# Splitting one quarter of the adjacency conversion between the Scalar and Vector engines in the packing phase

A Trainium2 kernel in raw Bass, reviewed for correctness before it was run.

## The reference

~~~python
import numpy as np
import jax
import jax.numpy as jnp
def _softmax(x, axis=-1):
    return jax.nn.softmax(x, axis=axis)
def _gelu(x):
    return jax.nn.gelu(x, approximate=True)
def _silu(x):
    return jax.nn.silu(x)
def _sigmoid(x):
    return jax.nn.sigmoid(x)
def _layernorm(x, axis=-1, eps=1e-05):
    m = jnp.mean(x, axis=axis, keepdims=True)
    v = jnp.var(x, axis=axis, keepdims=True)
    return (x - m) / jnp.sqrt(v + eps)
def _scatter_add(tgt, idx, src, axis=0):
    return tgt.at[idx].add(src)
def _segment_sum(src, seg, n):
    return jax.ops.segment_sum(src, seg, n)
kernel_name = 'mk_adj_preln_d2_adj_r2_c1e627'
def setup_inputs(seed: int=0):
    np.random.seed(seed)
    _w = jnp.asarray
    def _rec_inputs():
        import jax
        import jax.numpy as jnp
        _gk = jax.random.key(seed)
        x = -0.000929 + 1 * jax.random.normal(jax.random.fold_in(_gk, 1), (8192, 128), jnp.float32)
        _w = (1.0 + jnp.arange(8192, dtype=jnp.float32)) ** (-0.5)
        _w = _w / _w.mean()
        _pij = jnp.clip(0.000244141 * _w[:, None] * _w[None, :], 0.0, 1.0)
        _a = jax.random.uniform(jax.random.fold_in(_gk, 2), (8192, 8192)) < _pij
        adj = _a.astype(jnp.int32)
        return (x, adj)
    x, adj = _rec_inputs()
    def _L0_gnn_setup():
        import jax, jax.numpy as jnp
        import numpy as np
        NEG_INF = -1000000000.0
        key = jax.random.key(seed)
        k1, k2, k3, k4 = jax.random.split(key, 4)
        N, Fin, Fout = (4096, 128, 128)
        h = jax.random.normal(k1, (N, Fin), dtype=jnp.float32)
        adj = jax.random.randint(k2, (N, N), 0, 2, dtype=jnp.int32)
        W = jax.random.normal(k3, (Fin, Fout), dtype=jnp.float32) * (1.0 / np.sqrt(Fin))
        a = jax.random.normal(k4, (2 * Fout,), dtype=jnp.float32) * (1.0 / np.sqrt(2 * Fout))
        return {'h': h, 'adj': adj, 'W': W, 'a': a}
    _L0_gnn_all = _L0_gnn_setup()
    _L0_gnn_in = {k: v for k, v in _L0_gnn_all.items() if k in ('W', 'a')}
    del _L0_gnn_all
    def _L1_gnn_setup():
        import jax, jax.numpy as jnp
        import numpy as np
        N = 4096
        D_IN = 128
        D_OUT = 128
        ALPHA = 0.2
        NEG = -9000000000000000.0
        key = jax.random.key(seed)
        k1, k2, k3, k4 = jax.random.split(key, 4)
        input = jax.random.normal(k1, (N, D_IN), dtype=jnp.float32)
        adj = jax.random.randint(k2, (N, N), 0, 2, dtype=jnp.int32)
        lim_w = 1.414 * np.sqrt(6.0 / (D_IN + D_OUT))
        W = jax.random.uniform(k3, (D_IN, D_OUT), jnp.float32, -lim_w, lim_w)
        lim_a = 1.414 * np.sqrt(6.0 / (2 * D_OUT + 1))
        a = jax.random.uniform(k4, (2 * D_OUT, 1), jnp.float32, -lim_a, lim_a)
        return {'input': input, 'adj': adj, 'W': W, 'a': a}
    _L1_gnn_all = _L1_gnn_setup()
    _L1_gnn_in = {k: v for k, v in _L1_gnn_all.items() if k in ('W', 'a')}
    del _L1_gnn_all
    return {'x': x, 'adj': adj, 'L0_gnn_W': _L0_gnn_in['W'], 'L0_gnn_a': _L0_gnn_in['a'], 'L1_gnn_W': _L1_gnn_in['W'], 'L1_gnn_a': _L1_gnn_in['a']}
def reference(x, adj, L0_gnn_W, L0_gnn_a, L1_gnn_W, L1_gnn_a):
    import jax
    import jax.numpy as jnp
    def _L0_gnn_ref(h, adj, W, a):
        import jax, jax.numpy as jnp
        import numpy as np
        NEG_INF = -1000000000.0
        Fout = W.shape[1]
        Wh = h @ W
        a1, a2 = (a[:Fout], a[Fout:])
        s_key = Wh @ a1
        s_qry = Wh @ a2
        e = jax.nn.leaky_relu(s_qry[:, None] + s_key[None, :], negative_slope=0.2)
        scores = jnp.where(adj > 0, e, jnp.float32(NEG_INF))
        attention = jax.nn.softmax(scores, axis=1)
        h_prime = attention @ Wh
        return jax.nn.elu(h_prime)
    def _L1_gnn_ref(input, adj, W, a):
        import jax, jax.numpy as jnp
        import numpy as np
        N = 4096
        D_IN = 128
        D_OUT = 128
        ALPHA = 0.2
        NEG = -9000000000000000.0
        h = input @ W
        a1 = a[:D_OUT, 0]
        a2 = a[D_OUT:, 0]
        e = (h @ a1)[:, None] + (h @ a2)[None, :]
        e = jnp.where(e > 0, e, ALPHA * e)
        e = jnp.where(adj > 0, e, NEG)
        attention = jax.nn.softmax(e, axis=1)
        h_prime = attention @ h
        return jax.nn.elu(h_prime)
    h = jnp.maximum(_layernorm(x, axis=-1), 0.0)
    x = x + _L0_gnn_ref(h, adj, L0_gnn_W, L0_gnn_a)
    h = jnp.maximum(_layernorm(x, axis=-1), 0.0)
    x = x + _L1_gnn_ref(h, adj, L1_gnn_W, L1_gnn_a)
    return x
_drawn_inputs = setup_inputs
def setup_inputs(seed=0):
    import zlib
    import numpy as np
    out = dict(_drawn_inputs(seed))
    spreads = {}
    factors = {}
    for name, (base, spread) in spreads.items():
        noise = np.random.default_rng([zlib.crc32(name.encode()), seed]).standard_normal(out[name].shape)
        drawn = base * np.exp(spread * noise) if base else spread * noise
        out[name] = jnp.asarray(drawn.astype(out[name].dtype))
    for name, factor in factors.items():
        out[name] = (out[name] * factor).astype(out[name].dtype)
    return out
~~~

## The kernel before

This version passed the check below.

Parts that the change does not touch are left out, as marked.

~~~python
from contextlib import ExitStack
import numpy as np
import concourse.bass as bass
from concourse import mybir
from concourse.alu_op_type import AluOpType as ALU
ACT = mybir.ActivationFunctionType
AX = mybir.AxisListType
F32 = mybir.dt.float32
BF16 = mybir.dt.bfloat16
I32 = mybir.dt.int32
U16 = mybir.dt.uint16
P = 128
WORD = 16
NW = P // WORD
FIND = 8
DEAL = 6
OPENING = ((1, 16), (2, 8), (3, 5), (2, 8), (4, 3), (4, 3))
Q, SLIM = 4, 2
CELLS = 16
RING = 4
CH = 4
EPS = 1e-5
ALPHA = 0.2
MASKED = -1e30
FLOOR = -1e28
BLOCK_CODE = 1 << WORD
CONSTANTS = 7
class Chain:
    def __init__(self, eng, sem):
        self.eng, self.sem, self.n = eng, sem, 0
    def done(self, ins):
        ins.then_inc(self.sem, 1)
        self.n += 1
    def wait(self):
        self.eng.wait_ge(self.sem, self.n)
    def link(self, ins):
        self.done(ins)
        self.wait()
    def restart(self):
        if self.n:
            self.wait()
            self.eng.sem_clear(self.sem)
            self.n = 0
def gat_two_layers(nc, x, adj, W0, a0, W1, a1, ident_c, code_c, bitmask_c, block_c, lane_c, iota_c, before_c, out):
    N, F = x.shape
    T = N // P
    T2 = T // 2
    NC2 = T // CH // 2
    LD = 4
    LW = N // LD
    LB = LW // P
    VW = F + 3
    QC, KC, ONE = F, F + 1, F + 2
    VS = VW + 1
    opening = [o for k, o in enumerate(OPENING) if sum(n for n, _ in OPENING[:k + 1]) <= T]
    first_alike = sum(n for n, _ in opening)
    NO = len(opening)
    NP = NO + (T - first_alike) // Q
    SL = max(-(-T // g) * g for g in [SLIM, DEAL] + [g for _, g in opening])
    PW = NW + 1
    NG = -(-T // SLIM)
    table = nc.dram_tensor("value_table", [N, VS], F32, kind="Internal").ap()
    x1 = nc.dram_tensor("x_between_layers", [N, F], F32, kind="Internal").ap()
    layer_in, layer_out = [x, x1], [x1, out]
    with ExitStack() as ctx:
        def sb(name, shape, dt=F32):
            return ctx.enter_context(nc.sbuf_tensor(name, shape, dt))
        def sem(name):
            return ctx.enter_context(nc.semaphore(name))
        def sem2(name):
            return [sem(f"{name}{i}") for i in range(2)]
        ident = sb("ident", [P, P])
        ones = sb("ones", [P, P])
        code_f = sb("code_f", [P, NW])
        code = sb("code", [P, NW], BF16)
        bitmask = sb("bitmask", [P, P], U16)
        blockcode = sb("blockcode", [P, T])
        lane = sb("lane", [P, 1])
        iota = sb("iota", [P, P])
        lanes_before = sb("lanes_before", [P, P])
        Wx = [sb(f"Wx{l}", [P, F + 2]) for l in range(2)]
        acol = [sb(f"acol{l}", [P, 2]) for l in range(2)]
        WT = sb("WT", [P, P])
        xin = sb("xin", [P, 2, CH, F])
        stat = sb("stat", [P, 2, 4, CH])
        hrow = sb("hrow", [P, 2, CH, F])
        vrow = sb("vrow", [P, 2, CH, VS])
        vsum = sb("vsum", [P, CH, VS])
        qcol = sb("qcol", [P, T])
        sumrep = sb("sumrep", [P, VS])
        gathered = sb("gathered", [P, max(RING * CELLS * VS, LD * LW)])
        rows = gathered[:, 0:RING * CELLS * VS].rearrange("p (r c w) -> p r c w", r=RING, c=CELLS)
        adj_in = gathered[:, 0:LD * LW].bitcast(I32).rearrange("p (k n) -> p k n", k=LD)
        occ = sb("occ", [P, T])
        occ01 = sb("occ01", [P, T])
        base = sb("base", [P, T])
        cnt = sb("cnt", [P, 2])
        top = sb("top", [P, NW, FIND])
# ... lines 99 to 127 left out
        gsum = scratch[0:1, 3 * FIND * P:]
        a01 = pr[:, :, :].rearrange("p b c -> p (b c)")[:, 0:N // 2].bitcast(BF16).rearrange("p (k n) -> p k n", k=LD)
        hT = pr[:, :, 0:CH * P]
        kr = sb("kr", [P, 2, Q, P])
# ... lines 132 to 144 left out
        obuf = sb("obuf", [P, 2, Q, F])
        ps = ctx.enter_context(nc.psum_tensor("ps", [P, 8, 512], F32))
        kT = [ps[:, b, :].rearrange("p (t i) -> p t i", t=Q) for b in range(2)]
        mrep = kT
        qrep = [ps[:, 2 + b, :].rearrange("p (t i) -> p t i", t=Q) for b in range(2)]
        prod = [ps[:, 4 + 2 * b:6 + 2 * b, :].rearrange("p k (t w) -> p (k t) w", t=Q // 2)[:, :, 0:VW] for b in range(2)]
        s_const, s_memset, s_W, s_init = sem("s_const"), sem("s_memset"), sem("s_W"), sem("s_init")
        s_wt, s_wts, s_wa, s_was = sem("s_wt"), sem("s_wts"), sem("s_wa"), sem("s_was")
        s_cen, s_var, s_std = sem2("s_cen"), sem2("s_var"), sem2("s_std")
        s_xin, s_h, s_hT, s_hTs = sem2("s_xin"), sem2("s_h"), sem2("s_hT"), sem2("s_hTs")
        s_wh, s_vrow, s_q, s_vs, s_tab = sem2("s_wh"), sem2("s_vrow"), sem2("s_q"), sem2("s_vs"), sem2("s_tab")
        s_sum, s_sumrep = sem("s_sum"), sem("s_sumrep")
        s_adj = [sem(f"s_adj{i}") for i in range(LD)]
        s_conv = [sem(f"s_conv{i}") for i in range(LD)]
        s_pack = [sem(f"s_pack{i}") for i in range(LD)]
        s_code, s_cntT, s_occ, s_cnt = sem2("s_code"), sem2("s_cntT"), sem("s_occ"), sem("s_cnt")
        s_relu, s_place, s_dist, s_lane, s_items, s_dealt = sem("s_relu"), sem("s_place"), sem("s_dist"), sem("s_lane"), sem("s_items"), sem("s_dealt")
        s_slots, s_packed = sem("s_slots"), sem("s_packed")
        s_idx, s_rows, s_zq = [[sem(f"{n}{r}") for r in range(RING)] for n in ("s_idx", "s_rows", "s_zq")]
        s_kr, s_kT, s_mb, s_mrep = [[sem(f"{n}{r}") for r in range(RING)] for n in ("s_kr", "s_kT", "s_mb", "s_mrep")]
        s_d, s_p, s_pv, s_fall, s_corr = [[sem(f"{n}{r}") for r in range(RING)] for n in ("s_d", "s_p", "s_pv", "s_fall", "s_corr")]
        s_qb, s_qrep, s_hmin, s_em, s_fin = sem("s_qb"), sem("s_qrep"), sem("s_hmin"), sem("s_em"), sem("s_fin")
        s_xres, s_out = sem2("s_xres"), sem2("s_out")
        s_held = sem("s_held")
        s_vchain, s_gchain = sem("s_vchain"), sem("s_gchain")
        class Tiles:
            def __init__(self, p):
                if isinstance(p, int) and p < NO:
                    self.first, (self.n, self.G) = sum(n for n, _ in opening[:p]), opening[p]
                else:
                    self.first, self.n, self.G = p * Q - (NO * Q - first_alike), Q, SLIM
            def cells(self, flat):
                return flat[:, 0:self.n * self.G * P].rearrange("p (t s i) -> p t s i", t=self.n, s=self.G)
        def each_set(eng, body):
            p = 0
            while p < NP:
                rounds = (NP - 2 - p) // RING if p > NO else 0
                if rounds < 1:
                    body(p, Tiles(p), p % RING, p % 2)
                    p += 1
                    continue
                with eng.Fori(0, rounds) as j:
                    for i in range(p, p + RING):
                        body(j * RING + i, Tiles(j * RING + i), i % RING, i % 2)
                p += rounds * RING
        def half(p):
            return p // 2
        def registers(eng, name, start):
            regs = [eng.alloc_register(f"{name}{r}") for r in range(RING)]
            for r in regs:
                eng.reg_mov(r, start)
            return regs
        def chunk(dram, c):
            return dram[bass.ds(c * (CH * P), CH * P), :].rearrange("(q p) f -> p q f", p=P)
        def credit(eng, *sems):
            for s in sems:
                eng.sem_inc(s, 1)
        def hold(eng, s, value):
            eng.wait_ge(s, value)
            eng.sem_inc(s_held, 1)
        block = ctx.enter_context(nc.Block())
        @block.sync
        def _(sp):
            for dst, src in ((ident, ident_c), (code_f, code_c), (bitmask, bitmask_c), (blockcode, block_c),
                             (lane, lane_c), (iota, iota_c), (lanes_before, before_c)):
                sp.dma_start(dst[:, :], src).then_inc(s_const, 16)
            for l, (W, a) in enumerate(((W0, a0), (W1, a1))):
                sp.dma_start(Wx[l][:, 0:F], W).then_inc(s_W, 16)
                with nc.allow_non_contiguous_dma(reason="256 numbers"):
                    sp.dma_start(acol[l][:, :], a.rearrange("(s p) -> p s", p=P)).then_inc(s_W, 16)
            def load_x(layer):
                with sp.Fori(0, NC2) as cc:
                    for b in range(2):
                        sp.wait_ge(s_cen[b], layer * NC2 + cc + 1)
                        sp.dma_start(xin[:, b], chunk(layer_in[layer], 2 * cc + b)).then_inc(s_xin[b], 16)
            def load_adj():
                with sp.Fori(0, T2) as tt:
                    for b in range(2):
                        t = 2 * tt + b
                        for k in range(LD):
                            sp.wait_ge(s_conv[k], t + 1)
                            sp.dma_start(adj_in[:, k], adj[bass.ds(t * P, P), k * LW:(k + 1) * LW]).then_inc(s_adj[k], 16)
            def rows_of(dram, S):
                return dram[bass.ds(S.first * P, S.n * P), :].rearrange("(t i) f -> i t f", t=S.n)
            def residual_and_store(layer):
                def store(p, b):
                    sp.wait_ge(s_fin, layer * NP + p + 3)
                    S = Tiles(p)
                    sp.dma_start(rows_of(layer_out[layer], S), obuf[:, b, 0:S.n]).then_inc(s_out[b], 16)
                def body(p, S, r, b):
                    sp.wait_ge(s_fin, layer * NP + p + 1)
                    sp.dma_start(xres[:, b, 0:S.n], rows_of(layer_in[layer], S)).then_inc(s_xres[b], 16)
                    if isinstance(p, int) and p == 0:
                        return
                    store(p - 1, 1 - b)
                each_set(sp, body)
                store(NP - 1, 1)
                for b in range(2):
                    sp.wait_ge(s_out[b], 16 * (NP // 2) * (layer + 1))
            load_x(0)
            load_adj()
            residual_and_store(0)
            load_x(1)
            residual_and_store(1)
        @block.gpsimd
        def _(pool):
            chain = Chain(pool, s_gchain)
            unit = registers(pool, "pool_unit", 1)
            def sum_values(layer):
                chain.link(pool.memset(vsum[:, :, :], 0.0))
                chain.restart()
                with pool.Fori(0, NC2) as cc:
                    for b in range(2):
                        pool.wait_ge(s_vrow[b], layer * NC2 + cc + 2)
                        ins = pool.tensor_tensor(vsum[:, :, 0:VW], vsum[:, :, 0:VW], vrow[:, b, :, 0:VW], ALU.add)
                        chain.link(ins)
                        pool.sem_inc(s_vs[b], 1)
                    chain.restart()
            def gather(layer):
                for b in range(2):
                    pool.wait_ge(s_tab[b], 16 * NC2 * (layer + 1))
                def gather_group(S, r, g):
                    u = pool.snap(unit[r])
                    hold(pool, s_pv[r], u)
                    c = S.n * S.G
                    pool.tensor_copy(idxs[:, r, 0:c].rearrange("p (t s) -> p t s", t=S.n),
                                     idx[:, bass.ds(S.first, S.n), bass.ds(g * S.G, S.G)]).then_inc(s_idx[r], 1)
                    n = [pool.value_load(nslots[0:1, bass.ds(S.first + i, 1)], min_val=1, max_val=T) for i in range(S.n)]
# ... lines 273 to 299 left out
        def _(act):
            unit = registers(act, "act_unit", 1)
            landed = registers(act, "act_landed", 0)
            def project(layer):
# ... lines 304 to 314 left out
                def values(cc, b):
                    c = layer * NC2 + cc
                    if isinstance(c, int):
                        if c:
                            act.wait_ge(s_tab[b], 16 * c)
                    else:
                        with act.If(c > 0):
                            hold(act, s_tab[b], 16 * c)
# ... lines 323 to 343 left out
            def attend(layer):
# ... lines 345 to 375 left out
                    act.wait_ge(s_qrep, layer * NP + p + 1)
                    score(p, S, r, b, 0)
                    if not (isinstance(p, int) and p == NP - 1):
                        spread_query(Tiles(p + 1), 1 - b)
                def elu_exponential(p, S, b):
                    act.wait_ge(s_hmin, layer * NP + p + 1)
                    act.activation(hmin[:, b, 0:S.n], hmin[:, b, 0:S.n], ACT.Exp).then_inc(s_em, 1)
                def body(p, S, r, b):
                    if isinstance(p, int) and p == 0:
                        spread_query(S, 0)
                        first_score(p, S, r, b)
                        return
                    r1, b1, S1 = (r - 1) % RING, 1 - b, Tiles(p - 1)
                    if T <= S1.G:
                        first_score(p, S, r, b)
                        exponentials(S1, r1, b1)
                        elu_exponential(p - 1, S1, b1)
                        return
                    n = act.value_load(npair[0:1, bass.ds(p - 1, 1)], min_val=1, max_val=T)
                    with act.If(n > S1.G):
                        exponentials(S1, r1, b1)
                        later_groups(p - 1, S1, r1, b1, n)
                        first_score(p, S, r, b)
                    with act.Else():
                        first_score(p, S, r, b)
                        exponentials(S1, r1, b1)
                    elu_exponential(p - 1, S1, b1)
                each_set(act, body)
                r, b, S = (NP - 1) % RING, (NP - 1) % 2, Tiles(NP - 1)
                exponentials(S, r, b)
                if T > S.G:
                    n = act.value_load(npair[0:1, NP - 1:NP], min_val=1, max_val=T)
                    with act.If(n > S.G):
                        later_groups(NP - 1, S, r, b, n)
                elu_exponential(NP - 1, S, b)
            def pack():
                def lanes(t):
                    act.wait_ge(s_place, t + 1)
                    for s in range(FIND):
                        ins = act.activation(lane_dist[:, s, :], iota[:, :], ACT.Abs, bias=less_lane[:, s:s + 1])
                    ins.then_inc(s_dist, 1)
                    act.wait_ge(s_dist, t + 1)
                    act.activation(at_lane[:, :, :], lane_dist[:, :, :], ACT.Relu, bias=1.0, scale=-1.0).then_inc(s_lane, 1)
                def count(t, b):
                    act.wait_ge(s_occ, t + 1)
                    act.activation(occ01[:, :], occ[:, :], ACT.Sign, accum_out=cnt[:, b:b + 1]).then_inc(s_cnt, 1)
                def convert(t):
                    act.wait_ge(s_adj[1], 16 * (t + 1))
                    act.wait_ge(s_pack[1], t + 1)
                    act.activation(a01[:, 1, :], adj_in[:, 1, :], ACT.Relu).then_inc(s_relu, 1)
                    act.wait_ge(s_relu, t + 1)
                    act.activation(a01[:, 1, :], a01[:, 1, :], ACT.Sign).then_inc(s_conv[1], 1)
                convert(0)
                count(0, 0)
                convert(1)
                lanes(0)
                with act.Fori(0, T2 - 1) as j:
                    for i in (2, 3):
                        count(2 * j + i - 1, (i - 1) % 2)
                        convert(2 * j + i)
                        lanes(2 * j + i - 1)
                count(T - 1, 1)
                lanes(T - 1)
            credit(act, *s_hTs, *s_vrow, *s_q)
            project(0)
            pack()
            act.wait_ge(s_packed, 1)
            attend(0)
            project(1)
            attend(1)
        @block.vector
        def _(dve):
            chain = Chain(dve, s_vchain)
            unit = registers(dve, "dve_unit", 1)
            def init():
                dve.memset(ones[:, :], 1.0).then_inc(s_memset, 1)
                chain.done(dve.memset(vrow[:, :, :, VW - 1:VS], 1.0))
                chain.done(dve.memset(acc[:, :, :, :], 0.0))
                dve.wait_ge(s_const, 16 * CONSTANTS)
                chain.link(dve.tensor_copy(code[:, :], code_f[:, :]))
                dve.sem_inc(s_init, 1)
                for l in range(2):
                    dve.wait_ge(s_wt, l + 1)
                    dve.tensor_copy(WT[:, :], ps[:, 0, 0:P]).then_inc(s_wts, 1)
                    dve.wait_ge(s_wa, l + 1)
                    qh = 1 - l
                    dve.tensor_copy(Wx[l][:, F:F + 1], ps[:, 1, qh:qh + 1]).then_inc(s_was, 1)
                    dve.tensor_copy(Wx[l][:, F + 1:F + 2], ps[:, 1, 1 - qh:2 - qh]).then_inc(s_was, 1)
                chain.restart()
            def layernorm(layer):
                def centre(cc, b):
                    c = layer * NC2 + cc
                    xb, cb = xin[:, b], cen[:, b]
                    total, mean = stat[:, b, 3, :], stat[:, b, 0, :]
                    dve.wait_ge(s_h[b], c + 1)
                    dve.wait_ge(s_xin[b], 16 * (c + 1))
                    chain.link(dve.tensor_reduce(total, xb, AX.X, ALU.add))
                    chain.link(dve.tensor_scalar(mean, total, 1.0 / F, None, ALU.mult))
                    dve.tensor_tensor(cb, xb, stat[:, b, 0, :, None].to_broadcast([P, CH, F]), ALU.subtract).then_inc(s_cen[b], 1)
                def scale(cc, b):
# ... lines 476 to 520 left out
            def dealt_at(e):
                return dealt[:, bass.ds(e * DEAL, DEAL), :]
            dealt_ps = ps[:, 4, 0:DEAL * PW].rearrange("p (s w) -> p s w", s=DEAL)
            def keep_dealt(t, e):
                chain.done(dve.tensor_scalar(words[:, bass.ds(t, 1), bass.ds(e * DEAL, DEAL), :].rearrange("p t s w -> p (t s) w"),
                                             dealt_at(e)[:, :, 0:NW], -1.0, float(2 ** WORD - 1), ALU.mult, ALU.add))
                chain.done(dve.tensor_copy(idx[:, bass.ds(t, 1), bass.ds(e * DEAL, DEAL)].rearrange("p t s -> p (t s)"),
                                           dealt_at(e)[:, :, NW]))
            def next_deal():
                chain.link(dve.tensor_scalar(to_slot[:, :], to_slot[:, :], -float(DEAL), None, ALU.add))
            def further_deals(t, b):
                n = dve.value_load(load[0:1, bass.ds(t, 1)], min_val=0, max_val=2 * T)
                chain.restart()
                with dve.If(n > FIND):
                    rounds = (dve.value_load(nfind[0:1, bass.ds(t, 1)], min_val=0, max_val=T) + FIND - 1) // FIND
                    deals = (dve.value_load(nslots[0:1, bass.ds(t, 1)], min_val=1, max_val=T) + DEAL - 1) // DEAL
                    with dve.If(deals > 1):
                        with dve.Fori(1, deals) as e:
                            next_deal()
                            send_items()
                            take_dealt()
                            chain.link(dve.tensor_copy(dealt_at(e), dealt_ps))
                            chain.restart()
                    if T > FIND:
                        with dve.If(rounds > 1):
                            with dve.Fori(1, rounds):
                                for w in range(NW):
                                    chain.done(dve.match_replace(codes[:, b, w, :], top[:, w, :], codes[:, b, w, :], 0.0))
                                more = cnt[:, b:b + 1]
                                chain.done(dve.tensor_scalar(more, more, -float(FIND), None, ALU.add))
                                chain.done(dve.tensor_scalar(rank[:, :], rank[:, :], float(FIND), None, ALU.add))
                                chain.wait()
                                places(b)
                                dve.tensor_tensor(at_lane[:, :, :], to_lane[:, :, None].to_broadcast([P, FIND, P]),
                                                  iota[:, None, :].to_broadcast([P, FIND, P]), ALU.is_equal).then_inc(s_lane, 1)
                                find(b)
                                chain.restart()
                                with dve.Fori(0, deals) as e:
                                    send_items()
                                    take_dealt()
                                    chain.done(dve.tensor_tensor(dealt_at(e), dealt_at(e), dealt_ps, ALU.add))
                                    next_deal()
                                    chain.restart()
                    with dve.If(deals > 1):
                        with dve.Fori(1, deals) as e:
                            keep_dealt(t, e)
                            chain.restart()
            def pack():
                def convert(t, k):
                    dve.wait_ge(s_adj[k], 16 * (t + 1))
                    dve.wait_ge(s_pack[k], t + 1)
                    dve.tensor_scalar(a01[:, k, :], adj_in[:, k, :], 0.0, None, ALU.is_gt).then_inc(s_conv[k], 1)
                def count_slots(t, b):
                    pc = ps[:, 2 + b, :]
                    dve.wait_ge(s_cntT[b], half(t) + 1)
                    with nc.allow_low_precision(reason="small whole numbers"):
                        chain.done(dve.tensor_reduce(nfind[0:1, bass.ds(t, 1)], pc[0:1, 0:P], AX.X, ALU.max))
                    chain.done(dve.tensor_scalar(total[:, 0:1], pc[0:1, P + 1:P + 2], float(P - 1), None, ALU.add))
                    chain.done(dve.tensor_copy(rank[:, :], pc[:, P:P + 1]))
                    chain.wait()
                    chain.link(dve.tensor_scalar(total[:, 1:2], total[:, 0:1], P.bit_length() - 1, None, ALU.logical_shift_right))
                    chain.link(dve.tensor_scalar(nslots[0:1, bass.ds(t, 1)], total[:, 1:2], 1.0, None, ALU.max))
                    chain.done(dve.scalar_tensor_tensor(load[0:1, bass.ds(t, 1)], total[:, 1:2], float(FIND - DEAL), nfind[0:1, bass.ds(t, 1)],
                                                        ALU.add, ALU.max))
                def keep_slots(t, b):
                    take_dealt()
                    chain.link(dve.tensor_copy(dealt_at(0), dealt_ps))
                    if T > min(FIND, DEAL):
                        further_deals(t, b)
                    keep_dealt(t, 0)
                def body(t, b, before, after):
                    pk = ps[:, 1 - b, 0:T * NW]
                    if after:
                        convert(t, 0)
                    if before:
                        for k in range(LD):
                            dve.wait_ge(s_pack[k], t + 1)
                        if not isinstance(t, int) or t > 1:
                            dve.wait_ge(s_cnt, t - 1)
                        dve.tensor_reduce(occ[:, :], pk.rearrange("p (c w) -> p c w", w=NW), AX.X, ALU.max).then_inc(s_occ, 1)
                        dve.wait_ge(s_occ, t)
                    if before:
                        chain.done(dve.scalar_tensor_tensor(base[:, :], occ[:, :], 0.0, blockcode[:, :], ALU.is_gt, ALU.mult))
                        chain.wait()
                        dve.tensor_tensor(codes[:, 1 - b], pk.rearrange("p (c w) -> p w c", w=NW),
                                          base[:, None, :].to_broadcast([P, NW, T]), ALU.add).then_inc(s_code[1 - b], 1)
                    if after:
                        convert(t, 2)
                    if before:
                        hold(dve, s_code[1 - b], half(t - 1) + 2)
                        if not (isinstance(t, int) and t == 1):
                            keep_slots(t - 2, b)
                        count_slots(t - 1, 1 - b)
                        places(1 - b)
                        dve.sem_inc(s_place, 1)
                        find(1 - b)
                        chain.wait()
                        send_items()
                    if after:
                        convert(t, 3)
                    chain.restart()
                body(0, 0, False, True)
# ... lines 623 to 627 left out
                keep_slots(T - 1, 1)
                alike = [(first_alike, T, NO, Q, SLIM)] if NP > NO else []
                for t0, t1, p0, n, G in [(Tiles(p).first, Tiles(p).first + Tiles(p).n, p, Tiles(p).n, Tiles(p).G)
                                         for p in range(NO)] + alike:
# ... lines 632 to 645 left out
            def attend(layer):
# ... lines 647 to 659 left out
                def row_max(S, r, b, first):
# ... lines 661 to 664 left out
                    if first:
                        dve.memset(corr[:, b], 0.0).then_inc(s_fall[r], 1)
                        chain.link(dve.tensor_scalar(run, found[:, b, 0:S.n], FLOOR, None, ALU.max))
                    else:
                        chain.link(dve.tensor_tensor(new, found[:, b, 0:S.n], run, ALU.max))
                        dve.tensor_tensor(m_fall[:, b, 0:S.n], run, new, ALU.subtract).then_inc(s_fall[r], 1)
# ... lines 671 to 710 left out
                def body(p, S, r, b):
                    r1, b1, later = (r - 1) % RING, 1 - b, not (isinstance(p, int) and p == 0)
                    S1 = Tiles(p - 1) if later else None
                    mask_and_max(p, S, r, b, 0)
                    if later:
# ... lines 716 to 731 left out
                S = Tiles(NP - 1)
                normalise(S, (NP - 1) % RING, (NP - 1) % 2)
                add_residual(NP - 1, S, (NP - 1) % 2)
                chain.restart()
            credit(dve, *s_h, *s_cen, *s_conv, *s_code, s_fin, s_fin)
            init()
            layernorm(0)
# ... lines 739 to 746 left out
        def _(pe):
# ... lines 748 to 751 left out
                pe.wait_ge(s_memset, 1)
                pe.wait_ge(s_W, 16 * 4)
                for l in range(2):
                    if l:
                        pe.wait_ge(s_was, 2 * l)
                    pe.transpose(ps[:, 0, 0:P], Wx[l][:, 0:F], ident[:, :]).then_inc(s_wt, 1)
                    pe.wait_ge(s_wts, l + 1)
                    pe.matmul(ps[:, 1, 0:2], WT[:, :], acol[l][:, :], start=True, stop=True).then_inc(s_wa, 1)
                pe.wait_ge(s_was, 4)
            def project(layer):
                def transposes(cc, b):
                    c = layer * NC2 + cc
                    pe.wait_ge(s_h[b], c + 2)
                    pe.wait_ge(s_hTs[b], c + 1)
                    for q in range(CH):
                        ins = pe.transpose(ps[:, b, q * P:(q + 1) * P], hrow[:, b, q, :], ident[:, :])
                    ins.then_inc(s_hT[b], 1)
                def products(cc, b):
                    c = layer * NC2 + cc
                    pe.wait_ge(s_hTs[b], c + 2)
                    pe.wait_ge(s_vrow[b], c + 1)
                    for q in range(CH):
                        ins = pe.matmul(ps[:, 2 + 2 * b + q // 2, (q % 2) * 256:(q % 2) * 256 + F + 2],
                                        hT[:, b, q * P:(q + 1) * P], Wx[layer][:, :], start=True, stop=True)
                    ins.then_inc(s_wh[b], 1)
                transposes(0, 0)
                with pe.Fori(0, NC2 - 1) as cc:
                    transposes(cc, 1)
                    products(cc, 0)
                    transposes(cc + 1, 0)
                    products(cc, 1)
                transposes(NC2 - 1, 1)
                products(NC2 - 1, 0)
                products(NC2 - 1, 1)
                for b in range(2):
                    pe.wait_ge(s_vs[b], NC2 * (layer + 1) + 1)
                for q in range(CH):
                    ins = pe.matmul(ps[:, 7, 0:VW], ones[:, :], vsum[:, q, 0:VW], start=(q == 0), stop=(q == CH - 1))
                ins.then_inc(s_sum, 1)
                pe.wait_ge(s_sumrep, layer + 1)
            def pack():
                def words_of(t, b):
                    third = not isinstance(t, int) or t > 1
                    if third:
                        deal_out()
                    pe.wait_ge(s_code[b], half(t) + 1)
                    for k in range(LD):
                        pe.wait_ge(s_conv[k], t + 2)
                        for c in range(LB):
                            at = (k * LB + c) * NW
                            ins = pe.matmul(ps[:, b, at:at + NW], a01[:, k, c * P:(c + 1) * P], code[:, :],
                                            start=True, stop=True)
                        ins.then_inc(s_pack[k], 1)
                        if k == 0 and (third or t == 1):
                            counts_of(t - 1, 1 - b)
                        if k == 0 and third:
                            further_deals(t - 2)
                def counts_of(t, b):
                    pe.wait_ge(s_cnt, t + 1)
                    n = cnt[:, b:b + 1]
                    pe.transpose(ps[0:1, 2 + b, 0:P], n, ident[:, :])
                    pe.matmul(ps[:, 2 + b, P:P + 1], lanes_before[:, :], n, start=True, stop=True)
                    pe.matmul(ps[0:1, 2 + b, P + 1:P + 2], n, ones[:, 0:1], start=True, stop=True).then_inc(s_cntT[b], 1)
                def deal_out():
                    d, u = pe.snap(deal), pe.snap(turn)
                    pe.wait_ge(s_items, d)
                    pe.wait_ge(s_lane, u)
                    for s in range(FIND):
                        ins = pe.matmul(ps[:, 4, 0:DEAL * PW], at_lane[:, s, :], items[:, s].rearrange("p d w -> p (d w)"),
                                        start=(s == 0), stop=(s == FIND - 1))
                    ins.then_inc(s_dealt, 1)
                    pe.reg_add(deal, deal, 1)
                def further_deals(t):
                    if T <= min(FIND, DEAL):
                        pe.reg_add(turn, turn, 1)
                        return
                    n = pe.value_load(load[0:1, bass.ds(t, 1)], min_val=0, max_val=2 * T)
                    with pe.If(n > FIND):
                        rounds = (pe.value_load(nfind[0:1, bass.ds(t, 1)], min_val=0, max_val=T) + FIND - 1) // FIND
                        deals = (pe.value_load(nslots[0:1, bass.ds(t, 1)], min_val=1, max_val=T) + DEAL - 1) // DEAL
                        with pe.If(deals > 1):
                            with pe.Fori(1, deals):
                                deal_out()
                        pe.reg_add(turn, turn, 1)
                        if T > FIND:
                            with pe.If(rounds > 1):
                                with pe.Fori(1, rounds):
                                    with pe.Fori(0, deals):
                                        deal_out()
                                    pe.reg_add(turn, turn, 1)
                    with pe.Else():
                        pe.reg_add(turn, turn, 1)
                words_of(0, 0)
                words_of(1, 1)
                with pe.Fori(0, T2 - 1) as j:
# ... lines 847 to 853 left out
            def attend(layer):
# ... lines 855 to 888 left out
                each_set(pe, body)
            credit(pe, *s_hT, *s_pack, *s_pv)
            weights()
            project(0)
# ... lines 893 to 896 left out
def kernel(x, adj, L0_gnn_W, L0_gnn_a, L1_gnn_W, L1_gnn_a):
# ... lines 898 to 900 left out
    T = x.shape[0] // P
# ... lines 902 to 916 left out
    args = [nc.dram_tensor(k, a.shape, mybir.dt.from_np(a.dtype), kind="ExternalInput").ap() for k, a in arrays.items()]
    out = nc.dram_tensor("out_x", x.shape, F32, kind="ExternalOutput").ap()
    gat_two_layers(nc, *args, out)
    return run_bass_kernel_spmd(nc, [arrays], core_ids=[0]).results[0]["out_x"]
~~~

## The change

The packing phase turns each 128-row tile of the int32 adjacency into a bf16 0/1 matrix, in four column quarters of `LW` columns. The Vector engine used to convert quarters 0, 2 and 3 and the Scalar engine quarter 1. This version evens the load: quarter `SHARED = 2` is cut in half, with Vector taking the lower columns and Scalar the upper ones. Both engines then increment `s_conv[2]`, and the helper `converted(k, tiles)` gives the loader and the Tensor engine the matching count.

~~~diff
--- before.py
+++ after.py
@@ -47,8 +47,9 @@
     T2 = T // 2
     NC2 = T // CH // 2
     LD = 4
     LW = N // LD
+    SHARED = 2
     LB = LW // P
     VW = F + 3
     QC, KC, ONE = F, F + 1, F + 2
     VS = VW + 1
@@ -188,8 +189,10 @@
                         body(j * RING + i, Tiles(j * RING + i), i % RING, i % 2)
                 p += rounds * RING
         def half(p):
             return p // 2
+        def converted(k, tiles):
+            return (2 if k == SHARED else 1) * tiles + 1
         def registers(eng, name, start):
             regs = [eng.alloc_register(f"{name}{r}") for r in range(RING)]
             for r in regs:
                 eng.reg_mov(r, start)
@@ -221,9 +224,9 @@
                 with sp.Fori(0, T2) as tt:
                     for b in range(2):
                         t = 2 * tt + b
                         for k in range(LD):
-                            sp.wait_ge(s_conv[k], t + 1)
+                            sp.wait_ge(s_conv[k], converted(k, t))
                             sp.dma_start(adj_in[:, k], adj[bass.ds(t * P, P), k * LW:(k + 1) * LW]).then_inc(s_adj[k], 16)
             def rows_of(dram, S):
                 return dram[bass.ds(S.first * P, S.n * P), :].rearrange("(t i) f -> i t f", t=S.n)
             def residual_and_store(layer):
@@ -419,14 +422,14 @@
                 def count(t, b):
                     act.wait_ge(s_occ, t + 1)
                     act.activation(occ01[:, :], occ[:, :], ACT.Sign, accum_out=cnt[:, b:b + 1]).then_inc(s_cnt, 1)
                 def convert(t):
-                    act.wait_ge(s_adj[1], 16 * (t + 1))
-                    act.wait_ge(s_pack[1], t + 1)
-                    act.activation(a01[:, 1, :], adj_in[:, 1, :], ACT.Relu).then_inc(s_relu, 1)
-                    act.wait_ge(s_relu, t + 1)
-                    act.activation(a01[:, 1, :], a01[:, 1, :], ACT.Sign).then_inc(s_conv[1], 1)
-                convert(0)
+                    for i, (k, part) in enumerate(((1, slice(0, LW)), (SHARED, slice(LW // 2, LW)))):
+                        act.wait_ge(s_adj[k], 16 * (t + 1))
+                        act.wait_ge(s_pack[k], t + 1)
+                        act.activation(a01[:, k, part], adj_in[:, k, part], ACT.Relu).then_inc(s_relu, 1)
+                        act.wait_ge(s_relu, 2 * t + i + 1)
+                        act.activation(a01[:, k, part], a01[:, k, part], ACT.Sign).then_inc(s_conv[k], 1)
                 count(0, 0)
                 convert(1)
                 lanes(0)
                 with act.Fori(0, T2 - 1) as j:
@@ -568,9 +571,10 @@
             def pack():
                 def convert(t, k):
                     dve.wait_ge(s_adj[k], 16 * (t + 1))
                     dve.wait_ge(s_pack[k], t + 1)
-                    dve.tensor_scalar(a01[:, k, :], adj_in[:, k, :], 0.0, None, ALU.is_gt).then_inc(s_conv[k], 1)
+                    part = slice(0, LW // 2 if k == SHARED else LW)
+                    dve.tensor_scalar(a01[:, k, part], adj_in[:, k, part], 0.0, None, ALU.is_gt).then_inc(s_conv[k], 1)
                 def count_slots(t, b):
                     pc = ps[:, 2 + b, :]
                     dve.wait_ge(s_cntT[b], half(t) + 1)
                     with nc.allow_low_precision(reason="small whole numbers"):
@@ -795,9 +799,9 @@
                     if third:
                         deal_out()
                     pe.wait_ge(s_code[b], half(t) + 1)
                     for k in range(LD):
-                        pe.wait_ge(s_conv[k], t + 2)
+                        pe.wait_ge(s_conv[k], converted(k, t + 1))
                         for c in range(LB):
                             at = (k * LB + c) * NW
                             ins = pe.matmul(ps[:, b, at:at + NW], a01[:, k, c * P:(c + 1) * P], code[:, :],
                                             start=True, stop=True)
~~~

## The check

The check is the build for the chip, then a run in the instruction-level simulator with its race detector on. The run must end, and the outputs must be finite and agree with the reference within bounds. The ways it can end:

A. it passes
B. a data race: two accesses to the same memory (SBUF, PSUM or DRAM) that nothing orders, a PSUM bank conflict among them
C. a semaphore race: a wait that different increments can meet, or an increment or clear that is not ordered with a wait and can change what the wait sees
D. deadlock or hang: instructions wait on each other for ever, whether the build finds the cycle, the simulator stops, or the run times out
E. NaN or inf turns up in an output or on the way
F. wrong values: finite, but they differ from the reference by more than the check allows
G. a read of memory that was never written or still holds another tile's data, or an access out of bounds
H. the build refuses the kernel: no space, an operand or instruction that the hardware rules do not allow, or a check of the builder such as low-precision accumulation
I. the chip stops the program with an error

## The review, before the run

Sizes: N = 8192, so T = 64, `LW` = 2048 and `LB` = 16. Quarter 2 splits into columns 0:1024 on Vector and 1024:2048 on Scalar.

**Halves of `a01[:, 2]`.** The two slices are disjoint and cover the quarter. Both engines wait for `s_adj[k]` at `16 * (t + 1)` before reading and for `s_pack[k]` at `t + 1` before overwriting. Safe.

**`s_conv[2]` with two producers.** The credit gives 1, and each tile should add 2. Waits sit only at odd totals, `(2 if k == SHARED else 1) * tiles + 1`, so each needs both halves. Neither engine can run a tile ahead. Its next `s_adj[2]` comes from a DMA that waits for `converted(2, t)`, hence for both halves of the previous tile. No wait can be met by the wrong increment.

**`adj_in[:, 2]` reload.** The DMA waits for both halves through the same count. Safe.

**`s_relu`.** Scalar now adds two per tile and waits for `2 * t + i + 1`. For tile 0 that is 1 and 2; for tile 1 it is 3 and 4. These numbers assume that tile 0 went through Scalar's `convert`.

**Scalar's prologue.** This deserves the least trust. Before the change `pack()` ran `convert(0)`, `count(0, 0)`, `convert(1)`, `lanes(0)`. The diff removes `convert(0)` along with the old body of `convert`. The new loop ends at the `ACT.Sign` line, and the next statement is `count(0, 0)`. No other call converts tile 0 on Scalar: the remaining ones are `convert(1)` and `convert(2 * j + i)` for i = 2, 3.

Tracing each engine from there:

- Vector runs `body(0, 0, False, True)` and converts tile 0 of quarters 0 and 3 and the lower half of 2. `s_conv` becomes [2, 1, 2, 2].
- Tensor runs `words_of(0, 0)`. For k = 0 the wait of 2 is met and `s_pack[0]` becomes 2. For k = 1 it waits for `converted(1, 1)` = 2, but `s_conv[1]` holds only the credit of 1.
- Sync loads all of tile 0. For tile 1 it reloads quarter 0, then waits for `s_conv[1]` at `converted(1, 1)` = 2 and stops.
- Vector, in the body for t = 1, can convert quarter 0. It then waits for `s_pack[k]` at 2 for every k, and `s_pack[1]` is still 1. It never reaches the `tensor_reduce` that increments `s_occ`.
- Scalar stands in `count(0, 0)` at `act.wait_ge(s_occ, 1)`.

The cycle is Scalar on `s_occ`, Vector on `s_pack[1]`, Tensor on `s_conv[1]`, and the producer of `s_conv[1]` is Scalar itself, behind its own wait. The shown credits add only one to each `s_conv` and one to each `s_pack`, so none breaks it.

A second stop lies behind the first. If Scalar did reach `convert(1)`, its first Relu would bring `s_relu` to 1 while the next line waits for 3.

**Could another fault show first?** Up to the stall the accesses are those of the passing version, less the conversion of tile 0's quarter 1 and of the upper half of quarter 2. Tensor never reads either, since it stops at k = 1. No unwritten read or new race occurs before the stop.

**Build.** The slices are static and the Relu/Sign and `is_gt` operand types are unchanged. `converted` takes loop expressions linearly, as earlier waits did. Nothing new for the builder to refuse.

**Numerics.** Relu then Sign on 0/1 integers equals `is_gt` 0. Not reached.

Chances: A 2%, B 1%, C 1%, D 94%, E 0.3%, F 0.5%, G 0.5%, H 0.5%, I 0.2%.

Forecast: D

## The result

The version deadlocked.

~~~text
DeadlockException: Deadlock detected!
simulate(): machine quiescent with 42 timeline(s) still parked — deadlock:
  core 0 I-14521: parked on DeviceAcquire { device: Engine { engine: PE, component: WAIT_STAGE }, role: OTHER, parts: DeviceParts { mask: 65535, mode: 0 } }
  core 0 I-14521: parked on SemWait { wait: SyncWait { sync_type: semaphore, id: 139, ant_name: Some("s_conv1"), wait_mode: sem_ge_imm, wait_value: Some(2), wait_reg: None }, receive_overhead_ns: 29 }
  core 0 I-14522: parked on DeviceAcquire { device: Engine { engine: PE, component: WAIT_STAGE }, role: OTHER, parts: DeviceParts { mask: 65535, mode: 0 } }
  core 0 I-14523: parked on DeviceAcquire { device: Engine { engine: PE, component: WAIT_STAGE }, role: OTHER, parts: DeviceParts { mask: 65535, mode: 0 } }
  core 0 I-14524: parked on DeviceAcquire { device: Engine { engine: PE, component: WAIT_STAGE }, role: OTHER, parts: DeviceParts { mask: 65535, mode: 0 } }
  core 0 I-14525: parked on DeviceAcquire { device: Engine { engine: PE, component: WAIT_STAGE }, role: OTHER, parts: DeviceParts { mask: 65535, mode: 0 } }
  core 0 I-14526: parked on DeviceAcquire { device: Engine { engine: PE, component: WAIT_STAGE }, role: OTHER, parts: DeviceParts { mask: 65535, mode: 0 } }
  core 0 I-14527: parked on DeviceAcquire { device: Engine { engine: PE, component: WAIT_STAGE }, role: OTHER, parts: DeviceParts { mask: 65535, mode: 0 } }
  core 0 I-14528: parked on DeviceAcquire { device: Engine { engine: PE, component: WAIT_STAGE }, role: OTHER, parts: DeviceParts { mask: 65535, mode: 0 } }
  core 0 I-14539:
~~~

## The repair

A later version passed the same check. Against the failing version:

~~~diff
--- before.py
+++ after.py
@@ -423,18 +423,19 @@
                     act.wait_ge(s_occ, t + 1)
                     act.activation(occ01[:, :], occ[:, :], ACT.Sign, accum_out=cnt[:, b:b + 1]).then_inc(s_cnt, 1)
                 def convert(t):
                     for i, (k, part) in enumerate(((1, slice(0, LW)), (SHARED, slice(LW // 2, LW)))):
                         act.wait_ge(s_adj[k], 16 * (t + 1))
                         act.wait_ge(s_pack[k], t + 1)
                         act.activation(a01[:, k, part], adj_in[:, k, part], ACT.Relu).then_inc(s_relu, 1)
                         act.wait_ge(s_relu, 2 * t + i + 1)
                         act.activation(a01[:, k, part], a01[:, k, part], ACT.Sign).then_inc(s_conv[k], 1)
+                convert(0)
                 count(0, 0)
                 convert(1)
                 lanes(0)
                 with act.Fori(0, T2 - 1) as j:
                     for i in (2, 3):
                         count(2 * j + i - 1, (i - 1) % 2)
                         convert(2 * j + i)
                         lanes(2 * j + i - 1)
                 count(T - 1, 1)
~~~

## Why

The fault is a missing line. The diff removes `convert(0)` from the Scalar engine's `pack()` together with the old body of `convert`, and the new body is followed directly by `count(0, 0)`. The other calls are `convert(1)` and `convert(2 * j + i)` with i = 2, 3, so Scalar never converts tile 0.

Place the parties in code order first:

- Scalar: `count(0, 0)`, which begins with `act.wait_ge(s_occ, t + 1)`, stands before `convert(1)`. That call now holds Scalar's earliest increment of `s_conv[1]`.
- Tensor: in `words_of(0, 0)` the wait `pe.wait_ge(s_conv[k], converted(k, t + 1))` for k = 1 stands before the `s_pack[1]` increment of that pass.
- Vector: in the body for t = 1 the waits `dve.wait_ge(s_pack[k], t + 1)` stand before the `tensor_reduce` that increments `s_occ`.

Now the counts. Vector's credit leaves each `s_conv` at 1, and its tile 0 conversions raise entries 0, 2 and 3 to 2. Entry 1 stays at 1, because only Scalar increments it after the credit.

Tensor passes k = 0 and stops at k = 1, where `converted(1, 1)` = 2. Vector then waits for `s_pack[1]` to reach 2 while it holds only Tensor's credit of 1. Scalar waits for `s_occ` to reach 1, which Vector has not yet signalled. The increment that Tensor needs lies behind Scalar's own wait, so the cycle is closed.

Sync is held too. Before it reloads quarter 1 for tile 1 it waits for `s_conv[1]` at `converted(1, 1)` = 2.

The tool message agrees. A PE instruction is parked on `s_conv1` with `sem_ge_imm` and value 2. For k = 1 the wait value is t + 2, so value 2 is tile 0. The other PE entries shown are parked on that engine's `WAIT_STAGE`.

The repair restores one line, `convert(0)` before `count(0, 0)`. Tile 0's quarter 1 and the upper half of quarter 2 are then converted, `s_conv[1]` reaches 2 and `s_conv[2]` reaches 3, and Tensor can go on. The new `s_relu` targets also need that line: `2 * t + i + 1` gives 1 and 2 for tile 0 and 3 and 4 for tile 1, with two increments per call. The later version passed, so the line removes the cause and does not merely silence the detector.

Everything else in the change stands unaltered in the passing version and is not at fault: `SHARED`, `converted`, the loader's and Tensor's wait values, the half slices on both engines, and two engines incrementing `s_conv[2]`.

The printed message breaks off, so the parked positions of Scalar, Vector and Sync follow from the code and not from the tool. Vector's call of the body for t = 1 lies in omitted lines and is inferred from the pattern.

## On a chip

The same cycle would hang the chip, since every wait in it is a real semaphore wait, and each increment that would meet one lies behind another wait of the cycle. This rests on the code and on the Trainium skill, "Debugging Trainium Hangs", which lists an unsatisfiable set of semaphore waits as a cause of hangs and describes the execution timeout that ends them; a chip run is not run.

## The review in hindsight

The review was right in letter and cause. The deciding step was listing Scalar's remaining calls of `convert` and finding none for tile 0, then carrying the credits through: `s_conv` at [2, 1, 2, 2] against Tensor's wait for 2. The tool named exactly that wait.

One side remark holds on a condition that it does not state. It says that if Scalar reached `convert(1)`, "its first Relu would bring `s_relu` to 1 while the next line waits for 3". `convert(1)` opens with `act.wait_ge(s_adj[k], 16 * (t + 1))`, which is 32 for quarter 1. The loader issues that second DMA only after `s_conv[1]` reaches 2, as the review's own Sync bullet says. With `s_conv[1]` still at 1, Scalar would therefore stop before any Relu. The remark holds where `s_conv[1]` and `s_conv[2]` somehow reach the counts Tensor waits for, so that Scalar gets past its `s_occ` wait and the second loads arrive: then the `s_relu` mismatch is the next stop. The forecast does not depend on this.

## What to carry to other kernels

When the body of a helper is rewritten, recount its call sites as well: a software pipeline's prologue call for trip 0 may stand just below the definition, as here, and can go with the old body. For each semaphore, add up the credit and the increments made before the first wait, and check that no producer's first increment sits behind a wait that depends on it. Targets computed from the trip number, such as `2 * t + i + 1`, also assume that every earlier trip ran.
